# A change to a kernel

A Trainium2 kernel in raw Bass. Each change is traced through the code before it is run; then its result is given, and at the end why.

## The inputs

From the reference program:

~~~python
kernel_name = 'mk_adaln_attn_ffn_d1_seqx_r8_e28fe4'
~~~

The reference program's inputs, by name, type and shape:

~~~text
x: float32 [8, 128, 512]
itok_B_3_7: int32 [8]
itok_B_0_23: int32 [8]
L0_cond_weight: float32 [8, 512, 512]
L0_attn_wq: float32 [512, 512]
L0_attn_wk: float32 [128, 512]
L0_attn_wv: float32 [128, 512]
L0_attn_wo: float32 [512, 512]
L0_cond2_W: float32 [512, 512]
L0_cond2_b: float32 [512]
L0_cond2_lora_As: float32 [32, 512, 16]
L0_cond2_lora_Bs: float32 [32, 16, 512]
L0_ffn_gate_q: int32 [1376, 512]
L0_ffn_gate_scale: float32 [1376]
L0_ffn_gate_A: float32 [512, 32]
L0_ffn_gate_B: float32 [32, 1376]
L0_ffn_up_q: int32 [1376, 512]
L0_ffn_up_scale: float32 [1376]
L0_ffn_up_A: float32 [512, 32]
L0_ffn_up_B: float32 [32, 1376]
L0_ffn_down_q: int32 [512, 1376]
L0_ffn_down_scale: float32 [512]
L0_ffn_down_A: float32 [1376, 32]
L0_ffn_down_B: float32 [32, 512]
~~~

## The kernel

This version passes the check below. Parts that the changes do not touch are left out, as marked.

~~~python
from contextlib import ExitStack
import concourse.bass as bass
from concourse import mybir
ALU = mybir.AluOpType
ACT = mybir.ActivationFunctionType
AX_X = mybir.AxisListType.X
F32 = mybir.dt.float32
F32R = mybir.dt.float32r
BF16 = mybir.dt.bfloat16
I32 = mybir.dt.int32
P = 128
H = 512
KB = H // P
B, S = 8, 128
HALVES = 2
NB = B // HALVES
T = NB * S
NH, NKV, HD = 32, 8, 16
GROUPS = NH // NKV
PAIRS = NKV // 2
QK_SCALE = HD ** -0.5
ADAPTERS, SLOTS, R2 = 8, 32, 16
R = 32
I_TILES = 11
IP = I_TILES * P
PROJ = 6
Q_ZERO, Q_STEP, LR_SCALE, LORA_SCALE = 7.5, 0.005, 0.02, 2.0
D_CHUNKS = (I_TILES + 1) // 2
W_CHUNKS = I_TILES + D_CHUNKS
U_CHUNKS = W_CHUNKS - I_TILES % 2
PROJ_BANK = (4, 5, 6, 7, 0, 2)
ROT = 1 + GROUPS
S_BANK = (4, 5, 3)
ST_BANK = (6, 7)
LATE = D_CHUNKS - 3
ORDER = [x for s in range(8 * NB) for x in [("scores", s)] + ([("max", s // 8 - 1)] if s > 8 and s % 8 == 1 else [])]
ORDER.append(("max", NB - 1))
LEAD = 14
ON = NB - 1 + GROUPS
ST_ORDER = [0, 2, 4, 6, 1, 3, 5, 7]
MASKED = -1e30
REC = 0
EVACUATE_AT = 4
NORMALISE_AT = 1
SPLIT_AT = 2
SHIFT_AT = 6
RECIPROCALS_AT = (25, 26, 27, 28, 32, 33, 34, 35)
VALUES_AT = (0, 2)
WARM = (8, 12, 12, 3, 2, 10)
def adaln_attn_ffn(nc, xT, ids, cond_w, proj_w, wo_w, c2_w, c2_b, c2_A, c2_B, gu_q, dn_q, scales,
                   gA, uA, gB, uB, dA, dB, rope_tab, causal, eye, key_rows, head_cols, out):
    with ExitStack() as ctx:
        def sb(name, shape, dt):
            return ctx.enter_context(nc.sbuf_tensor(name, shape, dt))
        def sem(name):
            return ctx.enter_context(nc.semaphore(name))
        bank = [ctx.enter_context(nc.psum_tensor(f"bank{k}", [P, T], F32)) for k in range(8)]
        projw = sb("projw", [P, 2, KB, PROJ * P], F32R)
        wow = sb("wow", [P, 2, KB, H], F32R)
        guA = sb("guA", [P, 2, KB, 4, R], F32R)
        guB = sb("guB", [P, 2, IP], F32R)
        dnA = sb("dnA", [P, I_TILES, 4, R], F32R)
        dnB = sb("dnB", [P, H], F32R)
        headsel = sb("headsel", [NH, NKV, P], F32R)
        rope = sb("rope", [P, 2, S], F32)
# ... lines 66 to 76 left out
        with nc.sbuf_tensor("qlm0", [P, GROUPS, T], F32R) as qlm0:
# ... lines 78 to 90 left out
        with nc.sbuf_tensor("rawp", [P, KB, PROJ * P], F32) as raw_proj:
# ... lines 92 to 105 left out
        raw_w2 = stage_flat[:, 0:2048].rearrange("p (k n) -> p k n", k=KB)
        raw_wo = stage_flat[:, 2048:4096].rearrange("p (k n) -> p k n", k=KB)
        raw_B = stage_flat[:, 2048:2048 + IP]
        raw_dB = stage_flat[:, 2048 + IP:2048 + IP + H]
        raw_dA = stage_flat[:, 2048 + IP:2048 + IP + I_TILES * R].rearrange("p (n r) -> p n r", r=R)
        raw_guA = stage_flat[:, 2048:3072].rearrange("p (w k c r) -> p w k c r", w=2, k=KB, c=4)
        U_SLOT = (2, 3, 6, 7)
        R_SLOT = (2, 4, 5, 6, 7)
        kdup = (slots[:, 3, :], nrm[:, 1, :])
        qlm = (qlm0[:, :, :], wf[:, :, :].rearrange("p a n -> p (a n)").rearrange("p (j n) -> p j n", j=GROUPS))
        def hid(n, part):
            if n < 4:
                return xcf[:, 1024 * n + 512 * part:1024 * n + 512 * part + 512]
            at = (1024 * (n - 4) if n < 8 else 8192 + 1024 * (n - 8)) + 512 * part
            return arena[:, at:at + 512]
        def f(ap):
            return ap.bitcast(F32)
        def wi(m):
            return (m + 2) % 4
        wi_uses = [len([m for m in range(W_CHUNKS) if wi(m) == s]) for s in range(4)]
        def wait_convert(eng, i, m):
            s = wi(m)
            eng.wait_ge(s_wi[s], 16 * (i * wi_uses[s] + m // 4 + 1))
            if 2 <= m < I_TILES + 2:
                eng.wait_ge(s_gu, i * I_TILES + m - 1)
            elif m >= I_TILES + 2:
                eng.wait_ge(s_dn, i * D_CHUNKS + m - I_TILES - 1)
        s_wi = [sem(f"s_wi{n}") for n in range(4)]
# ... lines 134 to 136 left out
        s_x = [sem(f"s_xin{n}") for n in range(NB)]
        s_ids = sem("s_ids")
        s_rawp = [sem(f"s_rawp{n}") for n in range(KB)]
        s_condb = sem("s_condb")
        s_w2raw = sem("s_w2raw")
        s_raw = [sem(f"s_raw{n}") for n in range(4)]
        s_c2 = sem("s_c2")
        s_zeros = sem("s_zeros")
        s_la = sem("s_la")
        s_lb = sem("s_lb")
        s_reshi = sem("s_reshi")
        s_reslo = sem("s_reslo")
        s_w2lo = sem("s_w2lo")
        s_w2hi = sem("s_w2hi")
        s_wf = sem("s_wf")
        s_wfu = sem("s_wfu")
        s_hlo = sem("s_hlo")
        s_t = sem("s_t")
        s_y = sem("s_y")
        s_out = [sem(f"s_out{n}") for n in range(HALVES)]
        s_const = sem("s_const")
        s_projhi = sem("s_projhi")
        s_cond = sem("s_cond")
        s_xchi = sem("s_xchi")
        s_rope = sem("s_rope")
# ... lines 162 to 189 left out
        s_alo = sem("s_alo")
        s_p = sem("s_p")
        s_x1lo = sem("s_x1lo")
        s_init = sem("s_init")
# ... lines 194 to 219 left out
        def _(sp):
            def load_adapter(i, b):
                a = sp.value_load(ids_sb[0:1, i * NB + b:i * NB + b + 1], min_val=0, max_val=ADAPTERS - 1)
                sp.dma_start(adapter[b], cond_w[bass.ds(a, 1)].rearrange("a p n -> p (a n)")).then_inc(s_wc[b], 16)
            def load_x(i):
                for b in range(NB):
                    sp.dma_start(xres[:, :, S * b:S * b + S], xT[i, :, :, S * b:S * b + S]).then_inc(s_x[b], 16)
# ... lines 227 to 229 left out
            for i in range(HALVES):
# ... lines 231 to 246 left out
                for b in range(NB):
                    a = sp.value_load(ids_sb[0:1, B + i * NB + b:B + i * NB + b + 1], min_val=0, max_val=SLOTS - 1)
                    sp.dma_start(loraA[:, b, :, :].rearrange("p k r -> p (k r)"),
                                 c2_A[bass.ds(a, 1)].rearrange("a p n -> p (a n)")).then_inc(s_la, 16)
                    sp.dma_start(loraB[32 * b:32 * b + R2, :],
                                 c2_B[bass.ds(a, 1)].rearrange("a r n -> r (a n)")).then_inc(s_lb, 16)
                def load_w2():
                    sp.wait_ge(s_ST, (i + 1) * 8 * NB)
                    sp.dma_start(stage_flat[:, 0:2048], c2_w).then_inc(s_w2raw, 16)
                if i:
                    load_w2()
                else:
                    for r, parts in enumerate([[(0, gB), (IP, dB)], [(0, uB), (IP, dA)], [(0, gA), (512, uA)]]):
                        sp.wait_ge(s_reshi, (1, 3, 7)[r])
                        sp.wait_ge(s_reslo, (1, 3, 5)[r])
                        for at, src in parts:
                            sp.dma_start(stage_flat[:, 2048 + at:2048 + at + src.shape[1]],
                                         src).then_inc(s_raw[r + 1], 16)
                    load_w2()
                    sp.wait_ge(s_reshi, 8)
                    sp.wait_ge(s_reslo, 6)
                for m in range(W_CHUNKS):
                    s = wi(m)
                    if m < 2:
                        sp.wait_ge(s_condb, i * (NB - 1) + 2)
                    elif m < 4:
                        sp.wait_ge(s_w2lo, i * KB + KB)
                        sp.wait_ge(s_w2hi, i * KB + KB)
                    else:
                        sp.wait_ge(s_wf, i * W_CHUNKS + m - 3)
                        sp.wait_ge(s_wfu, i * U_CHUNKS + m - 3)
                    n = 512 if m == W_CHUNKS - 1 and I_TILES % 2 else 1024
                    src = gu_q[m] if m < I_TILES else dn_q[m - I_TILES, :, 0:n]
                    sp.dma_start(stage[:, s, 0:n].bitcast(I32), src).then_inc(s_wi[s], 16)
                if i + 1 < HALVES:
# ... lines 282 to 298 left out
        def _(act):
# ... lines 300 to 303 left out
            def project_hi(k):
                act.wait_ge(s_rawp[k], 16)
                nc.scalar.activation(projw[:, 0, k, :], raw_proj[:, k, :], ACT.Copy).then_inc(s_projhi, 1)
            def resident_hi(r):
                act.wait_ge(s_raw[r], 16 if r == 0 else 32)
                if r == 0:
                    nc.scalar.activation(wow[:, 0, :, :], raw_wo, ACT.Copy).then_inc(s_reshi, 1)
                elif r == 1:
                    nc.scalar.activation(guB[:, 0, :], raw_B, ACT.Copy).then_inc(s_reshi, 1)
                    nc.scalar.activation(dnB[:, :], raw_dB, ACT.Copy).then_inc(s_reshi, 1)
                elif r == 2:
                    nc.scalar.activation(guB[:, 1, :], raw_B, ACT.Copy).then_inc(s_reshi, 1)
                    for c in (0, 1, 3):
                        nc.scalar.activation(dnA[:, :, c, :], raw_dA, ACT.Copy).then_inc(s_reshi, 1)
                else:
                    nc.scalar.activation(guA[:, :, :, :, :], raw_guA, ACT.Copy).then_inc(s_reshi, 1)
            for i in range(HALVES):
                if i == 0:
                    project_hi(0)
                for k in range(KB):
                    act.wait_ge(s_cond, i * KB + k + 1)
                    nc.scalar.activation(xc[:, 0, k, :], bank[k][:, :], ACT.Copy).then_inc(s_xchi, 1)
                if i == 0:
                    for k in range(1, KB):
                        project_hi(k)
                    act.wait_ge(s_const, 16 * 7)
                def k_hi(t):
                    act.wait_ge(s_kdup[t], 32 * (i + 1))
                    nc.scalar.activation(khi[64:128, t, :], kdup[t][64:128, :], ACT.Copy).then_inc(s_khi, 1)
                def k_masked(t):
                    act.wait_ge(s_klo, i * 2 + t + 1)
                    for g in range(4):
                        nc.scalar.activation(khl[:, 4 * t + g, :], kdup[t], ACT.Copy,
                                             scale=keyrow[:, g:g + 1]).then_inc(s_km, 1)
                def q_hi(j):
                    act.wait_ge(s_rope, i * GROUPS + j + 1)
                    if i == 0 and j == 0:
                        act.wait_ge(s_projlo, KB)
                    for t in range(2):
                        for r in (t, 1 - t):
                            nc.scalar.activation(qhh[64 * r:64 * r + 64, t, j, :], slots[64 * t:64 * t + 64, 4 + j, :],
                                                 ACT.Copy).then_inc(s_qhi, 1)
# ... lines 346 to 354 left out
                def copy_shift(b):
                    act.wait_ge(s_shift, i * NB + b + 1)
                    nc.scalar.activation(qlm[1][64:64 + NH, :, S * b:S * b + S],
                                         f(qlm[0][64:64 + NH, :, S * b:S * b + S]), ACT.Copy).then_inc(s_shift2, 1)
                def evacuate(b):
                    act.wait_ge(s_pused, i * 8 + 2 * b + 2)
                    if b:
                        act.wait_ge(s_on, i * (NB - 1) + b)
                    nc.scalar.activation(pv[:, :], bank[0][:, :], ACT.Copy).then_inc(s_pv, 1)
                def attention_hi(b):
                    act.wait_ge(s_on, i * (NB - 1) + b + 1)
                    nc.scalar.activation(att[:, 0, :, S * b:S * b + S],
                                         nrm[:, b % 2, :].rearrange("p (j n) -> p j n", j=GROUPS),
                                         ACT.Copy).then_inc(s_ahi, 1)
                copy_shift(0)
                for b in range(NB):
                    for n in range(NKV):
                        if b and n == EVACUATE_AT:
                            evacuate(b - 1)
                        if b > 1 and n == SPLIT_AT:
                            attention_hi(b - 2)
                        act.wait_ge(s_ST, i * 32 + 8 * b + n + 1)
                        if b:
                            act.wait_ge(s_pused, i * 8 + 2 * b - (1 if n < 4 else 0))
                        nc.scalar.activation(slots[:, n, :], bank[ST_BANK[n % 2]][:, :], ACT.Exp,
                                             scale=QK_SCALE).then_inc(s_exp, 1)
                        if n == SHIFT_AT and b + 1 < NB:
                            copy_shift(b + 1)
                    if i == 0 and b < 3:
                        resident_hi(b)
                attention_hi(NB - 2)
                b = NB - 1
                for j in range(GROUPS):
                    act.wait_ge(s_onlast, i * GROUPS + j + 1)
                    nc.scalar.activation(att[:, 0, j, S * b:S * b + S], nrm[:, b % 2, S * j:S * j + S],
                                         ACT.Copy).then_inc(s_ahi, 1)
                act.wait_ge(s_w2raw, i * 16 + 16)
                for k in range(KB):
                    nc.scalar.activation(w2[:, 0, k, :], raw_w2[:, k, :], ACT.Copy).then_inc(s_w2hi, 1)
                for k in range(KB):
                    act.wait_ge(s_x1, i * KB + k + 1)
                    nc.scalar.activation(x1[:, 0, k, :], xres[:, k, :], ACT.Copy).then_inc(s_x1hi, 1)
                if i == 0:
                    resident_hi(3)
                def convert(m):
                    if m == W_CHUNKS - 1 and I_TILES % 2:
                        return
                    wait_convert(act, i, m)
                    nc.scalar.activation(wf[:, m % 2, 512:1024], stage[:, wi(m), 512:1024].bitcast(I32), ACT.Copy,
                                         bias=-Q_ZERO).then_inc(s_wfu, 1)
                for k in range(KB):
                    act.wait_ge(s_c2, i * KB + k + 1)
                    nc.scalar.activation(xb[:, 0, k, :], bank[k][:, :], ACT.Identity,
                                         bias=bias2[:, k:k + 1]).then_inc(s_xbhi, 1)
                convert(0)
                convert(1)
                def tanh(n):
                    act.wait_ge(s_g, i * I_TILES + n + 1)
                    nc.scalar.activation(slots[:, 4 + n % 2, :], slots[:, n % 2, :], ACT.Tanh,
                                         scale=0.5).then_inc(s_th, 1)
                def hidden_hi(n):
                    act.wait_ge(s_h, i * I_TILES + n + 1)
                    nc.scalar.activation(hid(n, 0), slots[:, U_SLOT[n % 4], :], ACT.Copy).then_inc(s_hhi, 1)
# ... lines 418 to 436 left out
                for m in range(I_TILES + 2, W_CHUNKS):
                    convert(m)
        @block.gpsimd
        def _(pool):
            nc.gpsimd.memset(vpad[:, :, :, :], 0.0).then_inc(s_zeros, 1)
            nc.gpsimd.memset(ones2[:, :, :], 0.0).then_inc(s_zeros, 1)
            nc.gpsimd.memset(lorah[:, :], 0.0).then_inc(s_zeros, 1)
            nc.gpsimd.memset(loraB[:, :], 0.0).then_inc(s_zeros, 1)
            pool.wait_ge(s_zeros, 4)
            nc.gpsimd.memset(ones2[:, 0, 0:16], 1.0).then_inc(s_zeros, 1)
            nc.gpsimd.memset(ones2[:, 1, 16:32], 1.0).then_inc(s_zeros, 1)
            pool.wait_ge(s_const, 16 * 7)
            def resident_lo(r):
                sub = nc.gpsimd.tensor_tensor
                pool.wait_ge(s_reshi, (1, 3, 7, 8)[r])
                if r == 0:
                    sub(wow[:, 1, :, :], raw_wo, f(wow[:, 0, :, :]), ALU.subtract).then_inc(s_reslo, 1)
                elif r == 1:
                    pool.wait_ge(s_p, 16)
                    sub(guB[96:128, 0, :], raw_B[96:128], f(guB[96:128, 0, :]), ALU.subtract).then_inc(s_reslo, 1)
                    sub(dnB[96:128, :], raw_dB[96:128], f(dnB[96:128, :]), ALU.subtract).then_inc(s_reslo, 1)
                    pool.wait_ge(s_reslo, 3)
                elif r == 2:
                    pool.wait_ge(s_p, 24)
                    sub(guB[96:128, 1, :], raw_B[96:128], f(guB[96:128, 1, :]), ALU.subtract).then_inc(s_reslo, 1)
                    pool.wait_ge(s_reslo, 4)
                    sub(dnA[:, :, 2, :], raw_dA, f(dnA[:, :, 0, :]), ALU.subtract).then_inc(s_reslo, 1)
                else:
                    sub(guA[:, :, :, 2, :], raw_guA[:, :, :, 2, :], f(guA[:, :, :, 0, :]), ALU.subtract).then_inc(s_reslo, 1)
            for i in range(HALVES):
                def rotate(t):
                    x, sw = slots[:, R_SLOT[t], :], slots[:, t % 2, :]
                    pool.wait_ge(s_sw, i * ROT + t + 1)
                    sw3 = sw.rearrange("p (b n) -> p b n", b=NB)
                    sin = rope[:, 1:2, :].broadcast_to([P, NB, S])
                    nc.gpsimd.tensor_tensor(sw3, sw3, sin, ALU.mult).then_inc(s_sin, 1)
                    pool.wait_ge(s_sin, i * GROUPS + t)
                    pool.wait_ge(s_cos, i * ROT + t + 1)
                    nc.gpsimd.tensor_tensor(x, x, sw, ALU.add).then_inc(s_rope, 1)
                pool.wait_ge(s_init, 3)
                if i:
                    pool.wait_ge(s_dno, i * KB)
                for b in range(NB):
                    pool.dma_start(ksel[64:64 + NH, :, S * b:S * b + S], headsel[:, :, :]).then_inc(s_sel, 16)
                for t in range(1, ROT):
                    rotate(t)
                for t in range(2):
                    pool.wait_ge(s_km, i * 8 + 4 * t + 4)
                    pool.dma_start(ksel[0:64, 4 * t:4 * t + 4, :], khl[0:64, 4 * t:4 * t + 4, :]).then_inc(s_ksel[t], 16)
                def normalise(b):
                    pool.wait_ge(s_pv, i * (NB - 1) + b + 1)
                    pool.wait_ge(s_rec, i * 16 + 4 * b + 4)
                    nc.gpsimd.tensor_tensor(nrm[:, b % 2, :], pv[:, :], nrm[:, b % 2, :], ALU.mult).then_inc(s_on, 1)
                def attention_lo(b):
                    pool.wait_ge(s_ahi, i * ON + b + 1)
                    nc.gpsimd.tensor_tensor(att[:, 1, :, S * b:S * b + S],
                                            nrm[:, b % 2, :].rearrange("p (j n) -> p j n", j=GROUPS),
                                            f(att[:, 0, :, S * b:S * b + S]), ALU.subtract).then_inc(s_alo, 1)
                for b in range(NB):
                    for n in range(NKV):
                        if b > 1 and n == NORMALISE_AT:
                            normalise(b - 2)
                        if b > 1 and n == SPLIT_AT + 1:
                            attention_lo(b - 2)
                        pool.wait_ge(s_exp, i * 32 + 8 * b + n + 1)
                        p = slots[:, n, :].rearrange("p (j q) -> p j q", j=GROUPS)
                        nc.gpsimd.affine_select(out=p, in_=p, compare_op=ALU.is_ge, fill=0.0, base=0,
                                                pattern=[[0, GROUPS], [1, S]],
                                                channel_multiplier=-1).then_inc(s_p, 1)
                    if i == 0 and b < 3:
                        resident_lo(b)
                normalise(NB - 2)
                attention_lo(NB - 2)
                b = NB - 1
                for j in range(GROUPS):
                    pool.wait_ge(s_ahi, i * ON + b + j + 1)
                    nc.gpsimd.tensor_tensor(att[:, 1, j, S * b:S * b + S], nrm[:, b % 2, S * j:S * j + S],
                                            f(att[:, 0, j, S * b:S * b + S]), ALU.subtract).then_inc(s_alo, 1)
                for k in range(KB):
                    pool.wait_ge(s_w2hi, i * KB + k + 1)
                    nc.gpsimd.tensor_tensor(w2[:, 1, k, :], raw_w2[:, k, :], f(w2[:, 0, k, :]),
                                            ALU.subtract).then_inc(s_w2lo, 1)
                for k in range(KB):
                    pool.wait_ge(s_x1hi, i * KB + k + 1)
                    nc.gpsimd.tensor_tensor(x1[:, 1, k, :], xres[:, k, :], f(x1[:, 0, k, :]),
                                            ALU.subtract).then_inc(s_x1lo, 1)
                if i == 0:
                    resident_lo(3)
                for n in range(I_TILES):
                    pool.wait_ge(s_hhi, i * I_TILES + n + 1)
                    nc.gpsimd.tensor_tensor(hid(n, 1), slots[:, U_SLOT[n % 4], :], f(hid(n, 0)),
                                            ALU.subtract).then_inc(s_hlo, 1)
        @block.vector
        def _(dve):
            dve.wait_ge(s_const, 16 * 7)
            nc.vector.tensor_scalar(scale[:, :], scale[:, :], Q_STEP, None, ALU.mult).then_inc(s_init, 1)
            nc.vector.tensor_copy(eyeb[:, :], eyef[:, :]).then_inc(s_init, 1)
            nc.vector.tensor_reduce(headrow[:, :], eyef[0:NH, 0:NH].rearrange("h (g j) -> h g j", j=GROUPS),
                                    AX_X, ALU.max).then_inc(s_headrow, 1)
            dve.wait_ge(s_headrow, 1)
            nc.vector.tensor_copy(headsel[:, :, :], headrow[:, :].rearrange("h (g o) -> h g o", o=1)
                                  .broadcast_to([NH, NKV, P])).then_inc(s_init, 1)
            def project_lo(k):
                dve.wait_ge(s_projhi, k + 1)
                nc.vector.tensor_tensor(projw[:, 1, k, :], raw_proj[:, k, :], f(projw[:, 0, k, :]),
                                        ALU.subtract).then_inc(s_projlo, 1)
            for i in range(HALVES):
                if i == 0:
                    project_lo(0)
                for k in range(KB):
                    dve.wait_ge(s_xchi, i * KB + k + 1)
                    nc.vector.tensor_tensor(xc[:, 1, k, :], bank[k][:, :], f(xc[:, 0, k, :]),
                                            ALU.subtract).then_inc(s_xclo, 1)
                if i == 0:
                    for k in range(1, KB):
                        project_lo(k)
                def rotate(t):
                    ps = bank[PROJ_BANK[t]]
                    dve.wait_ge(s_proj, i * PROJ + t + 1)
                    if t == 2:
                        dve.wait_ge(s_krope, i + 1)
                    if t >= 3:
                        dve.wait_ge(s_rope, i * GROUPS + t - 2)
                    nc.vector.stream_shuffle(slots[:, t % 2, :], ps[:, :],
                                             [16 * (p // 16) + (p + 8) % 16 for p in range(32)]).then_inc(s_sw, 1)
                    cos = rope[:, 0:1, :].broadcast_to([P, NB, S])
                    nc.vector.tensor_tensor(slots[:, R_SLOT[t], :].rearrange("p (b n) -> p b n", b=NB),
                                            ps[:, :].rearrange("p (b n) -> p b n", b=NB), cos,
                                            ALU.mult).then_inc(s_cos, 1)
                def rotate_k():
                    x, sw = slots[:, R_SLOT[0], :], slots[:, 0, :]
                    sw3 = sw.rearrange("p (b n) -> p b n", b=NB)
                    dve.wait_ge(s_sw, i * ROT + 1)
                    nc.vector.tensor_tensor(sw3, sw3, rope[:, 1:2, :].broadcast_to([P, NB, S]),
                                            ALU.mult).then_inc(s_ksin, 1)
                    dve.wait_ge(s_ksin, i + 1)
                    dve.wait_ge(s_cos, i * ROT + 1)
                    nc.vector.tensor_tensor(x, x, sw, ALU.add).then_inc(s_krope, 1)
                def k_lo(t):
                    dve.wait_ge(s_khi, i * 2 + t + 1)
                    nc.vector.tensor_tensor(kdup[t][64:128, :], kdup[t][64:128, :], f(khi[64:128, t, :]),
                                            ALU.subtract).then_inc(s_klo, 1)
                def q_lo(j):
                    dve.wait_ge(s_qhi, i * 16 + 4 * j + 3)
                    for t in range(2):
                        nc.vector.tensor_tensor(qlm[t][0:64, j, :], slots[64 * t:64 * t + 64, 4 + j, :],
                                                f(qhh[64 * t:64 * t + 64, t, j, :]), ALU.subtract).then_inc(s_qlo, 1)
                def maxima(s):
                    b, j, t = s // 8, s % 8 // 2, s % 2
                    at = S_BANK[ORDER.index(("scores", s)) % 3]
                    dve.wait_ge(s_S, i * 32 + s + 1)
                    nc.vector.tensor_reduce(mx[:, b % 2, 4 * t:4 * t + 4, j],
                                            bank[at][:, :].rearrange("p (g k) -> p g k", g=4),
                                            AX_X, ALU.max).then_inc(s_max, 1)
                def store_shift(b):
                    dve.wait_ge(s_mT, i * NB + b + 1)
                    at = S_BANK[ORDER.index(("max", b)) % 3]
                    mt = bank[at][0:NH, 0:S].rearrange("h (o q) -> h o q", o=1).broadcast_to([NH, GROUPS, S])
                    sel = headcol[:, :].rearrange("h (j o) -> h j o", o=1).broadcast_to([NH, GROUPS, S])
                    nc.vector.tensor_tensor(qlm[0][64:64 + NH, :, S * b:S * b + S], mt, sel,
                                            ALU.mult).then_inc(s_shift, 1)
                def reciprocal(b, j):
                    if j == 0:
                        dve.wait_ge(s_pused, i * 8 + 2 * b + 2)
                        if b >= 2:
                            dve.wait_ge(s_alo, i * ON + b - 1)
                    nc.vector.reciprocal(nrm[:, b % 2, S * j:S * j + S], bank[1 + b % 2][:, S * j:S * j + S]).then_inc(s_rec, 1)
                rotate(0)
                rotate_k()
# ... lines 606 to 611 left out
                def read(n):
                    kind, at = ORDER[n]
                    (maxima if kind == "scores" else store_shift)(at)
                q_lo(0)
                read(0)
# ... lines 617 to 629 left out
                for c in range(2):
                    nc.vector.tensor_copy(vp[:, :, :, c, 16 * c:16 * c + 16], vt[:, :, :, c, :]).then_inc(s_v, 1)
                todo = [(b, j) for b in range(NB - 1) for j in range(GROUPS)]
                for n in range(11, len(ORDER)):
                    read(n)
                    if n in RECIPROCALS_AT:
                        reciprocal(*todo.pop(0))
                for b, j in todo:
                    reciprocal(b, j)
                b = NB - 1
                for j in range(GROUPS):
                    reciprocal(b, j)
                    dve.wait_ge(s_rec, i * 16 + 4 * b + j + 1)
                    nc.vector.tensor_tensor(nrm[:, b % 2, S * j:S * j + S], bank[0][:, S * j:S * j + S],
                                            nrm[:, b % 2, S * j:S * j + S], ALU.mult).then_inc(s_onlast, 1)
                for k in range(KB):
                    dve.wait_ge(s_wo, i * KB + k + 1)
                    nc.vector.tensor_tensor(xres[:, k, :], bank[4 + k][:, :], xres[:, k, :],
                                            ALU.add).then_inc(s_x1, 1)
                for b in range(NB):
                    dve.wait_ge(s_lh, i * NB + b + 1)
                    nc.vector.tensor_scalar(lorah[32 * b:32 * b + R2, S * b:S * b + S],
                                            bank[4][32 * b:32 * b + R2, 0:S], LORA_SCALE, None,
                                            ALU.mult).then_inc(s_lhs, 1)
                for k in range(KB):
                    dve.wait_ge(s_xbhi, i * KB + k + 1)
                    nc.vector.scalar_tensor_tensor(out=xb[:, 1, k, :], in0=bank[k][:, :], scalar=bias2[:, k:k + 1],
                                                   in1=f(xb[:, 0, k, :]), op0=ALU.add,
                                                   op1=ALU.subtract).then_inc(s_xblo, 1)
                def low_rank(k, w, ps):
                    dve.wait_ge(s_zp, i * 3 + k + 1)
                    nc.vector.tensor_copy(z[:, w, :], ps[:, :]).then_inc(s_zhi, 1)
                    dve.wait_ge(s_zhi, i * 3 + k + 1)
                    nc.vector.tensor_tensor(z[R:2 * R, w, :], ps[R:2 * R, :], f(z[R:2 * R, w, :]),
                                            ALU.subtract).then_inc(s_z, 1)
                def convert(m):
                    wait_convert(dve, i, m)
                    nc.vector.tensor_scalar(wf[:, m % 2, 0:512], stage[:, wi(m), 0:512].bitcast(I32), -Q_ZERO, None,
                                            ALU.add).then_inc(s_wf, 1)
                def hidden(n):
                    g, u, th = slots[:, n % 2, :], slots[:, U_SLOT[n % 4], :], slots[:, 4 + n % 2, :]
                    dve.wait_ge(s_th, i * I_TILES + n + 1)
                    nc.vector.scalar_tensor_tensor(out=th, in0=th, scalar=1.0, in1=g, op0=ALU.add,
                                                   op1=ALU.mult).then_inc(s_h1, 1)
                    dve.wait_ge(s_h1, i * I_TILES + n + 1)
                    dve.wait_ge(s_u, i * I_TILES + n + 1)
                    nc.vector.scalar_tensor_tensor(out=u, in0=th, scalar=0.5, in1=u, op0=ALU.mult,
                                                   op1=ALU.mult).then_inc(s_h, 1)
                convert(0)
# ... lines 679 to 681 left out
                for n in range(I_TILES):
# ... lines 683 to 685 left out
                    dve.wait_ge(s_tgu, i * 2 * I_TILES + 2 * n + 1)
                    nc.vector.scalar_tensor_tensor(out=g, in0=gl[:, :], scalar=LR_SCALE, in1=g, op0=ALU.mult,
                                                   op1=ALU.add).then_inc(s_g, 1)
                    dve.wait_ge(s_tgu, i * 2 * I_TILES + 2 * n + 2)
                    nc.vector.scalar_tensor_tensor(out=u, in0=ul[:, :], scalar=LR_SCALE, in1=u, op0=ALU.mult,
                                                   op1=ALU.add).then_inc(s_u, 1)
                    if n:
# ... lines 693 to 699 left out
                for k in range(KB):
                    dve.wait_ge(s_dl, i * KB + k + 1)
                    nc.vector.scalar_tensor_tensor(out=slots[:, k, :], in0=bank[k][:, :], scalar=LR_SCALE,
                                                   in1=xres[:, k, :], op0=ALU.mult, op1=ALU.add).then_inc(s_t, 1)
                for k in range(KB):
                    dve.wait_ge(s_t, i * KB + k + 1)
                    dve.wait_ge(s_dno, i * KB + k + 1)
                    nc.vector.scalar_tensor_tensor(out=slots[:, k, :], in0=bank[4 + k][:, :],
                                                   scalar=scale[:, 2 * I_TILES + k:2 * I_TILES + k + 1],
                                                   in1=slots[:, k, :], op0=ALU.mult, op1=ALU.add).then_inc(s_y, 1)
        @block.tensor
        def _(pe):
            mm = nc.tensor.matmul
            def split3(ps, whi, wlo, xhi, xlo, start, stop):
                mm(ps, whi, xhi, start=start, stop=False)
                mm(ps, whi, xlo, start=False, stop=False)
                return mm(ps, wlo, xhi, start=False, stop=stop)
            def keep_warm(n, k):
                for _ in range(n):
                    mm(bank[k][:, :], eyeb[:, :], maskq[:, :], start=True, stop=True)
            pe.wait_ge(s_init, 3)
            keep_warm(WARM[0], 0)
            for i in range(HALVES):
# ... lines 723 to 737 left out
                def project(t, k):
                    last = split3(bank[PROJ_BANK[t]][:, :], projw[:, 0, k, P * t:P * t + P],
                                  projw[:, 1, k, P * t:P * t + P], xc[:, 0, k, :], xc[:, 1, k, :],
                                  k == 0, k == KB - 1)
                    if k == KB - 1:
                        last.then_inc(s_proj, 1)
# ... lines 744 to 751 left out
                def bank_read(n):
                    if n >= 3:
                        kind, at = ORDER[n - 3]
                        if kind == "scores":
                            pe.wait_ge(s_max, i * 32 + at + 1)
                        else:
                            pe.wait_ge(s_shift, i * NB + at + 1)
                    elif n == 0:
                        pe.wait_ge(s_cos, i * ROT + 2)
                def scores(s):
                    b, j, t = s // 8, s % 8 // 2, s % 2
                    n = ORDER.index(("scores", s))
                    ps = bank[S_BANK[n % 3]]
                    if b == 0:
                        pe.wait_ge(s_km, i * 8 + 4 * t + 4)
                        pe.wait_ge(s_qhi, i * 16 + 4 * j + 2 * t + 2)
                    bank_read(n)
                    mm(ps[:, :], eyeb[:, :], maskq[:, :], start=True, stop=False)
                    mm(ps[:, :], qhh[:, t, j, S * b:S * b + S], khl[:, 4 * t:4 * t + 4, S * b:S * b + S],
                       start=False, stop=True).then_inc(s_S, 1)
                def turn_max(b):
                    n = ORDER.index(("max", b))
                    bank_read(n)
                    pe.wait_ge(s_max, i * 32 + 8 * b + 8)
                    nc.tensor.transpose(bank[S_BANK[n % 3]][0:NH, 0:S],
                                        mx[:, b % 2, :, :].rearrange("p g j -> p (g j)"),
                                        eyef[:, :]).then_inc(s_mT, 1)
                def scores_turned(s):
# ... lines 780 to 785 left out
                    if s % 8 == 0:
                        pe.wait_ge(s_shift, i * NB + b + 1)
                    if g // 4 and ST_ORDER.index(4) == s % 8:
                        pe.wait_ge(s_shift2, i * NB + b + 1)
                    if s >= 2:
# ... lines 791 to 795 left out
                def values(b, c):
                    if b == 0:
                        pe.wait_ge(s_v, i * 2 + 2)
                    if c == 0 and b:
                        pe.wait_ge(s_pv, i * (NB - 1) + b)
                    if c == 0 and b > 1:
                        pe.wait_ge(s_rec, i * 16 + 4 * b - 4)
                    pe.wait_ge(s_p, i * 32 + 8 * b + 4 * c + 4)
                    for m in range(PAIRS):
                        mm(bank[0][32 * m:32 * m + 32, :], vpad[:, b, 2 * m + c, :], slots[:, 4 * c + m, :],
                           start=(c == 0), stop=(c == 1), tile_position=(0, 32 * m))
                    for m in range(PAIRS):
                        last = mm(bank[1 + b % 2][32 * m:32 * m + 32, :], ones2[:, c, :], slots[:, 4 * c + m, :],
                                  start=(c == 0), stop=(c == 1), tile_position=(0, 32 * m))
                    last.then_inc(s_pused, 1)
# ... lines 811 to 826 left out
                def issue(n):
                    kind, at = ORDER[n]
                    (scores if kind == "scores" else turn_max)(at)
                for n in range(8, 11):
                    issue(n)
                issued = 11
                for s in range(8 * NB):
                    b, n = s // 8, s % 8
                    scores_turned(s)
                    while issued < min(LEAD + s + 1 + s // 8, len(ORDER)):
                        issue(issued)
                        issued += 1
                    for c in range(2):
                        if b and n == VALUES_AT[c]:
                            values(b - 1, c)
                for c in range(2):
                    values(NB - 1, c)
                keep_warm(WARM[5], 3)
                if i == 0:
                    pe.wait_ge(s_reslo, 1)
                for j in range(GROUPS):
                    pe.wait_ge(s_alo, i * ON + NB + j)
                    for o in range(KB):
                        last = split3(bank[4 + o][:, :], wow[:, 0, j, P * o:P * o + P], wow[:, 1, j, P * o:P * o + P],
                                      att[:, 0, j, :], att[:, 1, j, :], j == 0, j == GROUPS - 1)
                        if j == GROUPS - 1:
                            last.then_inc(s_wo, 1)
                for k in range(KB):
                    pe.wait_ge(s_w2lo, i * KB + k + 1)
                    pe.wait_ge(s_x1lo, i * KB + k + 1)
                    if k == KB - 1:
                        pe.wait_ge(s_la, (i + 1) * 16 * NB)
# ... lines 859 to 861 left out
                                          xres[:, kk, S * b:S * b + S], start=(kk == 0), stop=(kk == KB - 1),
                                          tile_position=(0, 32 * b))
                            last.then_inc(s_lh, 1)
                    for o in range(KB):
                        split3(bank[o][:, :], w2[:, 0, k, P * o:P * o + P], w2[:, 1, k, P * o:P * o + P],
                               x1[:, 0, k, :], x1[:, 1, k, :], k == 0, False)
                pe.wait_ge(s_lb, (i + 1) * 16 * NB)
                pe.wait_ge(s_lhs, i * NB + NB)
                for o in range(KB):
                    mm(bank[o][:, :], loraB[:, P * o:P * o + P], lorah[:, :], start=False,
                       stop=True).then_inc(s_c2, 1)
                if i == 0:
                    pe.wait_ge(s_reslo, 6)
                for k in range(KB):
                    pe.wait_ge(s_xblo, i * KB + k + 1)
                    for w in range(2):
                        wt = guA[:, w, k, :, :].rearrange("p c r -> p (c r)")
                        mm(bank[5 + w][:, :], wt, xb[:, 0, k, :], start=(k == 0), stop=False)
                        last = mm(bank[5 + w][:, :], wt, xb[:, 1, k, :], start=False, stop=(k == KB - 1))
                        if k == KB - 1:
                            last.then_inc(s_zp, 1)
                for n in range(I_TILES):
                    ps = [bank[4 * (n % 2) + c] for c in range(4)]
                    if n >= 2:
                        pe.wait_ge(s_u, i * I_TILES + n - 1)
# ... lines 887 to 895 left out
                    for w in range(2):
                        last = mm(ps[2 + w][:, :], guB[:, w, P * n:P * n + P], z[:, w, :], start=True, stop=True)
                    last.then_inc(s_gu, 1)
                pe.wait_ge(s_u, i * I_TILES + I_TILES - 1)
                for c in range(D_CHUNKS):
                    m = I_TILES + c
                    if c == LATE:
                        pe.wait_ge(s_hlo, (i + 1) * I_TILES)
                        for n in range(I_TILES):
                            wt = dnA[:, n, :, :].rearrange("p c r -> p (c r)")
                            mm(bank[0][:, :], wt, hid(n, 0), start=(n == 0), stop=False)
                            last = mm(bank[0][:, :], wt, hid(n, 1), start=False, stop=(n == I_TILES - 1))
                        last.then_inc(s_zp, 1)
                    if c == LATE + 1:
                        pe.wait_ge(s_z, i * 3 + 3)
                        for o in range(KB):
                            mm(bank[o][:, :], dnB[:, P * o:P * o + P], z[:, 0, :], start=True,
                               stop=True).then_inc(s_dl, 1)
                    pe.wait_ge(s_wf, i * W_CHUNKS + m + 1)
# ... lines 915 to 925 left out
def kernel(**inputs):
# ... lines 927 to 931 left out
    def blocks(w):
        return w.reshape(-1, P, w.shape[1]).transpose(1, 0, 2).reshape(P, -1)
    def pad(w, axis):
        n = IP - w.shape[axis]
        return np.pad(w, [(0, n if d == axis else 0) for d in range(w.ndim)])
    arrays = {}
    arrays["xT"] = a["x"].reshape(HALVES, T, KB, P).transpose(0, 3, 2, 1)
# ... lines 939 to 959 left out
    arrays["gA"] = blocks(np.tile(a["L0_ffn_gate_A"], (1, 4)))
    arrays["uA"] = blocks(np.tile(a["L0_ffn_up_A"], (1, 4)))
    arrays["gB"] = np.tile(pad(a["L0_ffn_gate_B"], 1), (4, 1))
    arrays["uB"] = np.tile(pad(a["L0_ffn_up_B"], 1), (4, 1))
    arrays["dA"] = blocks(pad(a["L0_ffn_down_A"], 0))
    arrays["dB"] = np.tile(a["L0_ffn_down_B"], (4, 1))
# ... lines 966 to 968 left out
    arrays["rope_tab"] = np.tile(np.stack([np.cos(angle), np.sin(angle) * sign], 1), (P // HD, 1, 1)).astype(np.float32)
    q, k = np.arange(S)[:, None], np.arange(S)[None, :]
    arrays["causal"] = np.tile(np.where(k <= q, 0.0, MASKED), (1, NB)).astype(ml_dtypes.bfloat16)
# ... lines 972 to 976 left out
    for name, v in arrays.items():
        v = np.ascontiguousarray(v)
        ins[f"in_{name}_dram"] = v
        aps[name] = nc.dram_tensor(f"in_{name}_dram", v.shape, mybir.dt.from_np(v.dtype), kind="ExternalInput").ap()
    out = nc.dram_tensor("out_0_dram", (HALVES, P, KB, T), F32, kind="ExternalOutput").ap()
# ... lines 982 to 986 left out
~~~

## The check

Each version is built for the chip and then run in the instruction-level simulator with its race detector on. The run must end, and the outputs must be finite and agree with the reference within bounds. A version can fail by a data race, a semaphore race, a deadlock, NaN or inf, wrong values, a read of memory that it has not written, or a refusal by the build. The simulator fills memory that was never written with NaN and refuses most reads of bytes that still belong to an earlier tile.

## Change 1, to the kernel above

~~~diff
--- before.py
+++ after.py
@@ -44,7 +44,7 @@
 NORMALISE_AT = 1
 SPLIT_AT = 2
 SHIFT_AT = 6
-RECIPROCALS_AT = (25, 26, 27, 28, 32, 33, 34, 35)
+RECIPROCALS_AT = (28, 29, 30, 31)
 VALUES_AT = (0, 2)
 WARM = (8, 12, 12, 3, 2, 10)
 def adaln_attn_ffn(nc, xT, ids, cond_w, proj_w, wo_w, c2_w, c2_b, c2_A, c2_B, gu_q, dn_q, scales,
@@ -146,6 +146,7 @@
         s_lb = sem("s_lb")
         s_reshi = sem("s_reshi")
         s_reslo = sem("s_reslo")
+        s_wolo = sem("s_wolo")
         s_w2lo = sem("s_w2lo")
         s_w2hi = sem("s_w2hi")
         s_wf = sem("s_wf")
@@ -258,13 +259,17 @@
                 else:
                     for r, parts in enumerate([[(0, gB), (IP, dB)], [(0, uB), (IP, dA)], [(0, gA), (512, uA)]]):
                         sp.wait_ge(s_reshi, (1, 3, 7)[r])
-                        sp.wait_ge(s_reslo, (1, 3, 5)[r])
+                        if r:
+                            sp.wait_ge(s_reslo, 2 * r)
+                        else:
+                            sp.wait_ge(s_wolo, 1)
                         for at, src in parts:
                             sp.dma_start(stage_flat[:, 2048 + at:2048 + at + src.shape[1]],
                                          src).then_inc(s_raw[r + 1], 16)
-                    load_w2()
+                        if r == 0:
+                            load_w2()
                     sp.wait_ge(s_reshi, 8)
-                    sp.wait_ge(s_reslo, 6)
+                    sp.wait_ge(s_reslo, 5)
                 for m in range(W_CHUNKS):
                     s = wi(m)
                     if m < 2:
@@ -326,6 +331,7 @@
                 if i == 0:
                     for k in range(1, KB):
                         project_hi(k)
+                    resident_hi(0)
                     act.wait_ge(s_const, 16 * 7)
                 def k_hi(t):
                     act.wait_ge(s_kdup[t], 32 * (i + 1))
@@ -380,14 +386,14 @@
                                              scale=QK_SCALE).then_inc(s_exp, 1)
                         if n == SHIFT_AT and b + 1 < NB:
                             copy_shift(b + 1)
-                    if i == 0 and b < 3:
-                        resident_hi(b)
                 attention_hi(NB - 2)
                 b = NB - 1
                 for j in range(GROUPS):
                     act.wait_ge(s_onlast, i * GROUPS + j + 1)
                     nc.scalar.activation(att[:, 0, j, S * b:S * b + S], nrm[:, b % 2, S * j:S * j + S],
                                          ACT.Copy).then_inc(s_ahi, 1)
+                if i == 0:
+                    resident_hi(1)
                 act.wait_ge(s_w2raw, i * 16 + 16)
                 for k in range(KB):
                     nc.scalar.activation(w2[:, 0, k, :], raw_w2[:, k, :], ACT.Copy).then_inc(s_w2hi, 1)
@@ -395,6 +401,7 @@
                     act.wait_ge(s_x1, i * KB + k + 1)
                     nc.scalar.activation(x1[:, 0, k, :], xres[:, k, :], ACT.Copy).then_inc(s_x1hi, 1)
                 if i == 0:
+                    resident_hi(2)
                     resident_hi(3)
                 def convert(m):
                     if m == W_CHUNKS - 1 and I_TILES % 2:
@@ -446,23 +453,8 @@
             nc.gpsimd.memset(ones2[:, 0, 0:16], 1.0).then_inc(s_zeros, 1)
             nc.gpsimd.memset(ones2[:, 1, 16:32], 1.0).then_inc(s_zeros, 1)
             pool.wait_ge(s_const, 16 * 7)
-            def resident_lo(r):
-                sub = nc.gpsimd.tensor_tensor
-                pool.wait_ge(s_reshi, (1, 3, 7, 8)[r])
-                if r == 0:
-                    sub(wow[:, 1, :, :], raw_wo, f(wow[:, 0, :, :]), ALU.subtract).then_inc(s_reslo, 1)
-                elif r == 1:
-                    pool.wait_ge(s_p, 16)
-                    sub(guB[96:128, 0, :], raw_B[96:128], f(guB[96:128, 0, :]), ALU.subtract).then_inc(s_reslo, 1)
-                    sub(dnB[96:128, :], raw_dB[96:128], f(dnB[96:128, :]), ALU.subtract).then_inc(s_reslo, 1)
-                    pool.wait_ge(s_reslo, 3)
-                elif r == 2:
-                    pool.wait_ge(s_p, 24)
-                    sub(guB[96:128, 1, :], raw_B[96:128], f(guB[96:128, 1, :]), ALU.subtract).then_inc(s_reslo, 1)
-                    pool.wait_ge(s_reslo, 4)
-                    sub(dnA[:, :, 2, :], raw_dA, f(dnA[:, :, 0, :]), ALU.subtract).then_inc(s_reslo, 1)
-                else:
-                    sub(guA[:, :, :, 2, :], raw_guA[:, :, :, 2, :], f(guA[:, :, :, 0, :]), ALU.subtract).then_inc(s_reslo, 1)
+            pool.wait_ge(s_reshi, 1)
+            nc.gpsimd.tensor_tensor(wow[:, 1, :, :], raw_wo, f(wow[:, 0, :, :]), ALU.subtract).then_inc(s_wolo, 1)
             for i in range(HALVES):
                 def rotate(t):
                     x, sw = slots[:, R_SLOT[t], :], slots[:, t % 2, :]
@@ -503,8 +495,6 @@
                         nc.gpsimd.affine_select(out=p, in_=p, compare_op=ALU.is_ge, fill=0.0, base=0,
                                                 pattern=[[0, GROUPS], [1, S]],
                                                 channel_multiplier=-1).then_inc(s_p, 1)
-                    if i == 0 and b < 3:
-                        resident_lo(b)
                 normalise(NB - 2)
                 attention_lo(NB - 2)
                 b = NB - 1
@@ -520,8 +510,6 @@
                     pool.wait_ge(s_x1hi, i * KB + k + 1)
                     nc.gpsimd.tensor_tensor(x1[:, 1, k, :], xres[:, k, :], f(x1[:, 0, k, :]),
                                             ALU.subtract).then_inc(s_x1lo, 1)
-                if i == 0:
-                    resident_lo(3)
                 for n in range(I_TILES):
                     pool.wait_ge(s_hhi, i * I_TILES + n + 1)
                     nc.gpsimd.tensor_tensor(hid(n, 1), slots[:, U_SLOT[n % 4], :], f(hid(n, 0)),
@@ -536,6 +524,18 @@
             dve.wait_ge(s_headrow, 1)
             nc.vector.tensor_copy(headsel[:, :, :], headrow[:, :].rearrange("h (g o) -> h g o", o=1)
                                   .broadcast_to([NH, NKV, P])).then_inc(s_init, 1)
+            def resident_lo(r):
+                sub = nc.vector.tensor_tensor
+                dve.wait_ge(s_reshi, (1, 3, 7, 8)[r])
+                if r == 3:
+                    sub(guA[:, :, :, 2, :], raw_guA[:, :, :, 2, :], f(guA[:, :, :, 0, :]),
+                        ALU.subtract).then_inc(s_reslo, 1)
+                    return
+                sub(guB[96:128, r - 1, :], raw_B[96:128], f(guB[96:128, r - 1, :]), ALU.subtract).then_inc(s_reslo, 1)
+                if r == 1:
+                    sub(dnB[96:128, :], raw_dB[96:128], f(dnB[96:128, :]), ALU.subtract).then_inc(s_reslo, 1)
+                else:
+                    sub(dnA[:, :, 2, :], raw_dA, f(dnA[:, :, 0, :]), ALU.subtract).then_inc(s_reslo, 1)
             def project_lo(k):
                 dve.wait_ge(s_projhi, k + 1)
                 nc.vector.tensor_tensor(projw[:, 1, k, :], raw_proj[:, k, :], f(projw[:, 0, k, :]),
@@ -642,10 +642,15 @@
                     dve.wait_ge(s_rec, i * 16 + 4 * b + j + 1)
                     nc.vector.tensor_tensor(nrm[:, b % 2, S * j:S * j + S], bank[0][:, S * j:S * j + S],
                                             nrm[:, b % 2, S * j:S * j + S], ALU.mult).then_inc(s_onlast, 1)
+                if i == 0:
+                    resident_lo(1)
                 for k in range(KB):
                     dve.wait_ge(s_wo, i * KB + k + 1)
                     nc.vector.tensor_tensor(xres[:, k, :], bank[4 + k][:, :], xres[:, k, :],
                                             ALU.add).then_inc(s_x1, 1)
+                if i == 0:
+                    resident_lo(2)
+                    resident_lo(3)
                 for b in range(NB):
                     dve.wait_ge(s_lh, i * NB + b + 1)
                     nc.vector.tensor_scalar(lorah[32 * b:32 * b + R2, S * b:S * b + S],
@@ -843,7 +848,7 @@
                     values(NB - 1, c)
                 keep_warm(WARM[5], 3)
                 if i == 0:
-                    pe.wait_ge(s_reslo, 1)
+                    pe.wait_ge(s_wolo, 1)
                 for j in range(GROUPS):
                     pe.wait_ge(s_alo, i * ON + NB + j)
                     for o in range(KB):
@@ -871,7 +876,7 @@
                     mm(bank[o][:, :], loraB[:, P * o:P * o + P], lorah[:, :], start=False,
                        stop=True).then_inc(s_c2, 1)
                 if i == 0:
-                    pe.wait_ge(s_reslo, 6)
+                    pe.wait_ge(s_reslo, 5)
                 for k in range(KB):
                     pe.wait_ge(s_xblo, i * KB + k + 1)
                     for w in range(2):
~~~

### Trace

1. The diff in order.
- `RECIPROCALS_AT` shrinks from eight positions to four (28..31). It touches `nrm`, banks 1 and 2, and `s_rec`.
- A new semaphore `s_wolo` covers the low half of `wow`; `s_reslo` now totals 5.
- SP: the waits in the r loop change, and `load_w2()` moves to just after r=0. It touches `stage_flat`, `s_raw[1..3]` and `s_w2raw`.
- ACT: `resident_hi(0)` moves ahead of attention, (1) to after the last `att` copies, and (2) to after `x1hi`.
- Pool: `resident_lo` goes; one subtract into `wow[:, 1]` runs before the halves.
- DVE: `resident_lo(1)` follows the `s_onlast` work; (2) and (3) follow the `s_x1` adds.
- PE: waits `s_wolo` 1 and `s_reslo` 5.

2. Reciprocal positions. `todo` has 3 x 4 = 12 entries. Four are popped in the loop, which is b=0, j=0..3; the trailing `for b, j in todo` does b=1 and b=2. Total per half: 12 + 4 = 16, matching `i * 16`. ORDER has scores 0..9 at 0..9, max 0 at 10, max 1 at 19, max 2 at 28 and max 3 at 35, so length 36. No entry is lost.

3. Can the later b=0 reciprocals close a cycle? `reciprocal(0, 0)` after read 28 waits `s_pused` 2, which is `values(0, 1)` at s=10. At s=10 PE has issued below 14+10+1+1 = 26, and issue 25 needs only read 22, so `values(0, 1)` never needs read 28. Index 28 is issued at s=13 (limit 29), and `scores_turned(16)` needs `s_shift` 3, which is read 28 and precedes the reciprocal. After s=16 the limit is 33, so reads up to 32 are fed. Pool's `normalise(0)` at b=2, n=1 needs `s_rec` 4, which is after read 31. ACT's `attention_hi(0)` at b=2, n=2 follows it. Neither blocks indices 29..32. Acyclic as far as the printed waits go; part of `scores_turned` is left out.

4. Can the eight trailing reciprocals starve anyone? At s=19 the limit is 14+20+2 = 36, so PE issues everything there and DVE can leave its read loop. `reciprocal(1, 0)` needs `s_pused` 4: `values(1, 1)` at s=18. That call needs `s_p` 16 and, through c=0, `s_pv` 1; neither needs `s_rec` 8. `normalise(1)` at Pool b=3 needs `s_rec` 8, met after those four. `reciprocal(2, 0)` needs `s_pused` 6: `values(2, 1)` at s=26, whose c=0 waits `s_rec` 4 and `s_pv` 2. `evacuate(1)` needs `s_on` 1, available from step 3. It also needs `s_alo` 1, from Pool b=2, n=3. `values(3, 0)` waits `s_rec` 8 and `s_pv` 3; `evacuate(2)` needs `s_on` 2. `reciprocal(3, 0)` needs `s_pused` 8 and `s_alo` 2. Each is produced earlier. Half 1 adds 16, 8, 3 or 7 to the matching counts, with the same order.

5. Are banks or `nrm` overwritten before the delayed reads? Bank 1 is rewritten by `values(2)`, which waits `pe.wait_ge(s_rec, i * 16 + 4 * b - 4)` = 4; bank 2 by `values(3)`, at 8. `nrm[:, 0]` is reused under `s_alo` 1 and `nrm[:, 1]` under `s_alo` 2. Those waits close it.

6. `wow` moved early: does `resident_hi(0)` wait for a load that waits for ACT? It waits `s_raw[0]` 16; that DMA sits in left-out kernel lines. ACT has by then finished `xchi` and every `project_hi`, so a load held for projection staging or conditioning could proceed. The exact wait is not visible, so this stays a residual risk. Pool waits `s_reshi` 1 before its rotations; the K rotation is DVE's `rotate_k`, and `rotate(0..2)` need no `s_rope`. The first dependent on Pool is `rotate(3)`.

7. SP staging by count. `s_reshi`: 1 (wow), 3 (guB 0 and dnB), 7 (guB 1 and three of dnA), 8 (guA). `s_reslo`: 2, 4, 5. r=0 waits 1 and `s_wolo` 1, then overwrites `raw_wo` with gB and dB; both readers are done. r=1 waits 3 and `2 * r` = 2; r=2 waits 7 and 4. The weight loads wait 8 and 5. Every reader of slots 2 and 3 is covered. The extents end at 2048+1408+512 = 3968, inside 4096.

8. Does early `load_w2` overwrite something? It writes 0:2048, disjoint from the raw regions at 2048 onward, and keeps `s_ST` 32. Previously the r=1 and r=2 waits stood before it. Their ACT work preceded b=3's exps, and the low subtracts use only 2048 onward, so they add no protection visible for 0:2048. Slots 0 and 1 are reloaded only from m=2, after `s_w2lo` and `s_w2hi`.

9. Cycle test through the new order, half 0. ACT `resident_hi(1)` needs `s_raw[1]` 32, loaded before `load_w2`. DVE finishes `s_onlast`, then `resident_lo(1)` waits `s_reshi` 3; ACT's preceding `att` copies need only that `s_onlast`. `w2hi` needs `s_w2raw`, already issued once ST reaches 32. DVE's adds need `s_wo`, whose PE work needs `s_wolo` and `s_alo`, not `s_reslo`. `x1hi` follows `s_x1`, then `resident_hi(2)` needs `s_raw[2]`, sent after `s_reslo` 2. `resident_lo(2)` needs 7; SP sends gA and uA at `s_reslo` 4; `resident_hi(3)` gives 8; `resident_lo(3)` gives 5. Only then does DVE serve `s_lh`, which nothing in this chain needs. No cycle.

10. Are the DVE subtracts legal and ordered? Inputs `raw_B[96:128]` and `guB[96:128]` both start at partition 96, so the mixed-quadrant hang the Trainium skill describes for VectorE does not arise. The full-partition forms start at 0. Types match `project_lo`: F32 inputs, F32R output. The guA slice is [128, 2, 4, 32], three free dimensions, within the three-dimensional patterns. Removed Pool self-waits `s_p` 16, `s_p` 24 and `s_reslo` 3, 4 separated Pool instructions across cores; the DVE subtracts read bytes from DMA or ACT under `s_reshi`, never one another's output.

11. Do consumers wait? `wow[:, 1]`: `pe.wait_ge(s_wolo, 1)`. guA, guB, dnA and dnB: `pe.wait_ge(s_reslo, 5)`, which carries `s_reshi` 8. `s_reslo` has one engine incrementing it, so its thresholds stay unambiguous.

12. Weighing: no fault was found. The riskiest new access is SP overwriting 2048 onward while DVE now subtracts; `sp.wait_ge(s_reslo, 2 * r)` and the final `s_reslo` 5 close it. The remaining doubt is the unseen condition on the `s_raw[0]` load. The forecast is a pass.

Verdict before the run: it passes the check (chance of passing: 88 in 100).

### Result

The version passed the check.

## Why change 1 passed

A near version deadlocked:

~~~text
DeadlockException: Deadlock detected!
simulate(): machine quiescent with 41 timeline(s) still parked — deadlock:
  core 0 I-1256: parked on SemWait { wait: SyncWait { sync_type: semaphore, id: 133, ant_name: Some("s_w2hi"), wait_mode: sem_ge_imm, wait_value: Some(1), wait_reg: None }, receive_overhead_ns: 35 }
  core 0 I-1628: parked on SemWait { wait: SyncWait { sync_type: semaphore, id: 129, ant_name: Some("s_reshi"), wait_mode: sem_ge_imm, wait_value: Some(7), wait_reg: None }, receive_overhead_ns: 7 }
[cut]
~~~

From that version to this one:

~~~diff
--- before.py
+++ after.py
@@ -267,5 +267,6 @@
                             sp.dma_start(stage_flat[:, 2048 + at:2048 + at + src.shape[1]],
                                          src).then_inc(s_raw[r + 1], 16)
-                    load_w2()
+                        if r == 0:
+                            load_w2()
                     sp.wait_ge(s_reshi, 8)
                     sp.wait_ge(s_reslo, 5)
~~~

The easiest break is ACT's new order in half 0. After the last `att` copies ACT runs `resident_hi(1)`, then `act.wait_ge(s_w2raw, i * 16 + 16)`, and only after the `w2` and `x1` copies `resident_hi(2)`, which lifts `s_reshi` from 3 to 7. SP therefore must send `c2_w` before it waits for 7 at r=2. The lines `if r == 0:` / `load_w2()` do that: the load needs only `s_ST` at 32, which attention supplies.

The near version calls `load_w2()` after the whole loop. SP then stops at r=2 on `sp.wait_ge(s_reshi, (1, 3, 7)[r])` while ACT stops on `s_w2raw`, so neither can advance. The message fits: the `s_w2hi` wait for 1 is Pool's, starved by ACT. The `s_reshi` wait for 7 is likely SP's at r=2 or DVE's in `resident_lo(2)`; the cut message does not name the engine, nor does it print ACT's wait.

The kernel before the change also loaded after the loop, but there `resident_hi(0)` to (2) ran after attention batches 0 to 2, ahead of ACT's `s_w2raw` wait. The deciding rule comes from the code: each queue stops at a wait, so the increment must not lie behind a wait that depends on it.

On a chip. No chip run of this version is shown, and a pass in the simulator leaves that open.

The trace in hindsight. The forecast was right. Step 9 decided it: "already issued once ST reaches 32" closes the ACT and SP cycle, resting on the move that step 1 records, though without quoting `if r == 0:`. Step 12 named overwriting of the staging area as the riskiest access; the near run shows the place of `load_w2()` was the sharper edge.

A false detail, in step 4: "Half 1 adds 16, 8, 3 or 7 to the matching counts". The `s_p` count named in that step gains 32, by `i * 32`. The order is unaffected. In the same step, "It also needs `s_alo` 1" reads as `evacuate(1)`, which has no such wait; the wait is in `reciprocal(2, 0)`, at `if b >= 2:`.

Step 6 rested on the left-out load for `s_raw[0]`, and step 3 partly on left-out lines of `scores_turned`. The pass settles both doubts for the simulator.

To carry over. When work that raises a semaphore is moved behind a wait on one engine's queue, check that the DMA meeting that wait is not issued behind a wait for the moved work on the issuing queue.
